# A change to a kernel

A Trainium2 kernel in raw Bass. Each change is traced through the code before it is run; then its result is given, and at the end why.

## The inputs

From the reference program:

~~~python
kernel_name = 'mk_xattn_seq_d2_seqx_r8_9d7c83'
~~~

The reference program's inputs, by name, type and shape:

~~~text
x: float32 [32, 64, 128]
ctx_768: float32 [32, 64, 96]
L0_xattn_Wq1: float32 [128, 1024]
L0_xattn_Wk1: float32 [128, 1024]
L0_xattn_Wv1: float32 [128, 1024]
L0_xattn_Wo1: float32 [1024, 128]
L0_xattn_bo1: float32 [128]
L0_xattn_Wq2: float32 [128, 1024]
L0_xattn_Wk2: float32 [96, 1024]
L0_xattn_Wv2: float32 [96, 1024]
L0_xattn_Wo2: float32 [1024, 128]
L0_xattn_bo2: float32 [128]
L0_xattn_Wp: float32 [128, 1024]
L0_xattn_bp: float32 [1024]
L0_xattn_Wf: float32 [512, 128]
L0_xattn_bf: float32 [128]
L0_xattn_g1: float32 [128]
L0_xattn_b1: float32 [128]
L0_xattn_g2: float32 [128]
L0_xattn_b2: float32 [128]
L0_xattn_g3: float32 [128]
L0_xattn_b3: float32 [128]
L1_xattn_Wq: float32 [128, 128]
L1_xattn_bq: float32 [128]
L1_xattn_Wk: float32 [96, 128]
L1_xattn_bk: float32 [128]
L1_xattn_Wv: float32 [96, 128]
L1_xattn_bv: float32 [128]
L1_xattn_Wo: float32 [128, 128]
L1_xattn_bo: float32 [128]
L1_xattn_ln_g: float32 [128]
L1_xattn_ln_b: float32 [128]
L1_xattn_W1: float32 [128, 512]
L1_xattn_b1: float32 [512]
L1_xattn_W2: float32 [512, 128]
L1_xattn_b2: float32 [128]
~~~

## The kernel

This version passes the check below. Parts that the changes do not touch are left out, as marked.

~~~python
import concourse.bass as bass
from concourse import mybir
from contextlib import ExitStack
F32 = mybir.dt.float32
F32R = mybir.dt.float32r
ACT = mybir.ActivationFunctionType
ALU = mybir.AluOpType
AX = mybir.AxisListType
B, N, D, C = 32, 64, 128, 96
H, DH = 16, 64
H1 = D // H
FF = 4 * D
EPS = 1e-5
ROWS = 128
TILES = B * N // ROWS
T = 2
GB = T * ROWS // N
GR = T * ROWS
GROUPS = TILES // T
PAIRS = H // 2
BANK = 512
SELF, CROSS, GEGLU, CROSS2, FFN = range(5)
PHASES = 5
WITH_CTX = (CROSS, CROSS2)
K_BY_DVE = (3, 4)
Z_BY_ACT = (0, 1, 2)
def copiers(kind, i):
    if kind in ("fa", "fb"):
        return 1, 1
    if kind == "wt":
        return (1, 0) if i % 2 == 0 else (0, 1)
    if kind == "k":
        return (0, 1) if i in K_BY_DVE else (1, 0)
    if kind == "z":
        return (2, 0) if i in Z_BY_ACT else (1, 1)
    if kind in ("x", "qk", "at", "up1"):
        return 1, 0
    return 0, 1
class Step:
    def __init__(self, phase, first, turn=None, turns=1):
        self.phase, self.first, self.turn, self.turns = phase, first, turn, turns
        self.parity = first % 2
    def ahead(self, k):
        if self.first + k < GROUPS:
            return Step(self.phase, self.first + k, self.turn, self.turns)
        assert self.turn is None
        return Step(self.phase + 1, self.first + k - GROUPS) if self.phase + 1 < PHASES else None
    def before(self):
        return Step(self.phase, self.first - 1, self.turn, self.turns) if self.first > 0 else None
    def at(self, scale, offset=0):
        if self.turn is None:
            return self.first * scale + offset
        return self.turn * (2 * scale) + (self.first * scale + offset)
class Counts:
    def __init__(self):
        self.total, self.value, self.uses, self.start = {}, {}, [], {}
        self.fold(SELF)
        self.x(SELF, 0)
        self.x(SELF, 1)
        self.fold(CROSS)
        self.p(SELF, 0)
        for p in range(PHASES):
            for g in range(GROUPS):
                self.group(p, g)
    def tick(self, name, key, n=1):
        self.total[name] = self.total.get(name, 0) + n
        self.value[(name, *key)] = self.total[name]
    def use(self, kind, p, g, i=0):
        self.tick("full", (kind, p, g, i))
        for name, n in zip(("act", "dve"), copiers("up1" if kind == "up" and p == FFN else kind, i)):
            self.tick(name, (kind, p, g, i), n)
        self.uses.append((kind, p, g, i))
    def fold(self, p):
        for kind, n in (("wt", 6), ("fa", 4), ("fb", 4)):
            for i in range(n):
                self.use(kind, p, 0, i)
    def x(self, p, g):
        if p != CROSS2:
            for name in ("stats", "mean", "rstd", "biased"):
                self.tick(name, (p, g))
            if p == FFN:
                self.tick("summed2", (p, g))
        self.tick("normed", (p, g))
        if p != CROSS2:
            self.tick("high", (p, g))
            self.tick("rest", (p, g))
        if p in WITH_CTX:
            self.tick(f"ctx{g % 2}", (p, g), 16)
            self.tick("ctx_turned", (p, g))
        self.use("x", p, g)
    def p(self, p, g):
        for kind, n in {SELF: [("k", 8)], CROSS: [("k", 8)], CROSS2: [("qk", 1), ("v", 1)]}.get(p, [("up", 4)]):
            for i in range(n):
                self.use(kind, p, g, i)
                if kind == "up" and p == GEGLU:
                    self.tick("gelu", (p, g, i))
        if p == CROSS2:
            for t in range(T):
                self.tick("masked", (p, g, t))
    def group(self, p, g):
        self.start[("act", p, g)] = self.total["act"]
        self.start[("dve", p, g)] = self.total["dve"]
        self.start[("uses", p, g)] = len(self.uses)
        one, two = Step(p, g).ahead(1), Step(p, g).ahead(2)
        if p in (SELF, CROSS):
            for t in range(T):
                self.softmax(p, g, t)
            if one.phase != GEGLU:
                self.p(one.phase, one.first)
            for t in range(T):
                for i in range(4):
                    self.use("z", p, g, 4 * t + i)
                self.turned(p, g, t)
                if t == 0:
                    self.tick("out0", (p, g))
            if one.phase == GEGLU:
                self.p(one.phase, one.first)
            self.x(two.phase, two.first)
            self.use("out1", p, g)
        elif p == CROSS2:
            if one.phase == CROSS2:
                self.p(one.phase, one.first)
            self.softmax(p, g, 1)
            if g > 0:
                self.finish(p, g - 1)
            self.turned(p, g, 0)
            if one.phase == CROSS2:
                self.x(two.phase, two.first)
            self.tick("out0", (p, g))
            self.turned(p, g, 1)
            if one.phase == CROSS2:
                self.softmax(one.phase, one.first, 0)
            self.use("out1", p, g)
            for t in range(T):
                self.tick("norm", (p, g, t))
            if one.phase != CROSS2:
                self.x(two.phase, two.first)
                self.p(one.phase, one.first)
                self.finish(p, g)
        else:
            if one:
                self.p(one.phase, one.first)
            if two:
                self.x(two.phase, two.first)
            self.use("down", p, g)
            if one and one.phase == CROSS2:
                self.softmax(one.phase, one.first, 0)
    def softmax(self, p, g, t):
        for name in ("scores", "max", "shifted", "exp"):
            self.tick(name, (p, g, t))
        if p != CROSS2:
            for name in ("sums", "recip", "probs"):
                self.tick(name, (p, g, t))
    def turned(self, p, g, t):
        for c in range(2):
            self.tick("turned", (p, g, t, c))
        self.tick("pt_act", (p, g, t))
        if p != CROSS2:
            self.tick("pt_dve", (p, g, t))
    def finish(self, p, g):
        self.use("at", p, g)
        self.use("wo", p, g)
    def linear(self, of, step):
        v = of(step.first)
        if step.turn is None:
            return v
        per = of(step.first + 2) - v
        for n in range(1, step.turns):
            assert of(step.first + 2 * n) == v + n * per, step
        return step.turn * per + v
    def at(self, name, step, *rest, kind=None):
        head = (name,) if kind is None else (name, kind)
        tail = rest if kind is None else (rest or (0,))
        return self.linear(lambda g: self.value[(*head, step.phase, g, *tail)], step)
    def start_of(self, name, step):
        return self.linear(lambda g: self.start[(name, step.phase, g)], step)
    def bank(self, kind, step, i=0):
        return self.uses.index((kind, step.phase, step.first, i)) % 3
def attention_blocks(nc, w, out):
    cnt = Counts()
    ctx = ExitStack()
    with ctx:
        def sb(name, shape, dt=F32):
            return ctx.enter_context(nc.sbuf_tensor(name, shape, dt))
        def ps(name, shape):
            return ctx.enter_context(nc.psum_tensor(name, shape, F32))
        def sem(name):
            return ctx.enter_context(nc.semaphore(name))
        rows = sb("rows", [ROWS, TILES * D])
        rows2 = sb("rows2", [ROWS, TILES * D])
        ident = sb("ident", [128, 128])
        headmask = sb("headmask", [128, H])
        fold_a = [[sb(f"fold_a{p}{n}", [128, H, D], F32R) for n in "hr"] for p in (SELF, CROSS)]
        fold_b = [[sb(f"fold_b{p}{n}", [128, 2, PAIRS, D], F32R) for n in "hr"] for p in (SELF, CROSS)]
        wp = sb("wp", [D, 2 * FF])
        wp_s = [sb(f"wp_{n}", [D, 2 * FF], F32R) for n in "hr"]
        w1 = sb("w1", [D, FF])
        w1_s = [sb(f"w1_{n}", [D, FF], F32R) for n in "hr"]
        wf = sb("wf", [128, FF // 128, D])
        w2 = sb("w2", [128, FF // 128, D])
        wq1, wo1 = sb("wq1", [D, D]), sb("wo1", [D, D])
        wk1, wv1 = sb("wk1", [C, D]), sb("wv1", [C, D])
        cols = sb("cols", [128, 22])
        bias = sb("bias", [128, 6, D])
        neghalf = sb("neghalf", [128, T])
        seen, seen_act = sb("seen", [ROWS, 1]), sb("seen_act", [ROWS, 1])
        ctx_in = [sb(f"ctx_in{n}", [ROWS, T, C]) for n in range(2)]
        stats = [sb(f"stats{n}", [128, T, 6]) for n in range(2)]
        mv = [sb(f"mv{n}", [128, T, 2]) for n in range(2)]
        veps = [sb(f"veps{n}", [128, T]) for n in range(2)]
        rstd = [sb(f"rstd{n}", [128, T]) for n in range(2)]
        xn = sb("xn", [ROWS, T, D])
        xT = [sb(f"xT{n}", [D, GR]) for n in range(2)]
        cT = [sb(f"cT{n}", [C, GR]) for n in range(2)]
        src = [[sb(f"src{n}{m}", [D, GR], F32R) for m in "hr"] for n in range(2)]
        kt = sb("kt", [D, GB, H, N])
        zt = sb("zt", [128, GB, PAIRS, D])
        pr = [sb(f"pr{t}", [ROWS, H * N]) for t in range(T)]
        mx = sb("mx", [ROWS, T, H])
        sm = sb("sm", [ROWS, T, H])
        rc = sb("rc", [ROWS, T, H])
        pt = [sb(f"pt{t}", [128, PAIRS, ROWS]) for t in range(T)]
        raw = {SELF: {k: zt[:, n, :, :].rearrange("p a d -> p (a d)") for n, k in enumerate("kqvo")},
               CROSS: dict(zip("kqvo", (pr[0][:, :], pr[1][:, :], *(b[:, :, :].rearrange("p a n -> p (a n)") for b in pt))))}
        turned_w = {k: kt[:, n, :, :].rearrange("p h n -> p (h n)").rearrange("p (a k) -> p a k", k=128)
                    for n, k in enumerate("kqv")}
# ... lines 227 to 235 left out
        BIAS = 100
        FIRST_VECTORS = {G1: "L0_xattn_g1", B1_: "L0_xattn_b1", BIAS + BO1: "L0_xattn_bo1"}
        VECTORS = {G2: "L0_xattn_g2", B2_: "L0_xattn_b2", G3: "L0_xattn_g3", B3_: "L0_xattn_b3", G4: "L1_xattn_ln_g",
# ... lines 239 to 244 left out
        full = sem("stage_full")
        act = sem("stage_copied_act")
        dve = sem("stage_copied_dve")
        scores = sem("scores")
        maxed = sem("maxed")
# ... lines 250 to 286 left out
        def row_slice(buf, step, t=0, n=1):
            return buf[:, bass.ds(step.at(T * D, t * D), n * D)]
        def each_group(eng, body, tail_ffn=2):
            for p in range(PHASES):
                lead, tail = (2 if p == CROSS2 else 0), (tail_ffn if p == FFN else 2)
                for g in range(lead):
                    body(Step(p, g))
                turns = (GROUPS - tail - lead) // 2
                with eng.Fori(0, turns) as turn:
                    body(Step(p, lead, turn, turns))
                    body(Step(p, lead + 1, turn, turns))
                for g in range(GROUPS - tail, GROUPS):
                    body(Step(p, g))
        def halves(ap):
            return ap.rearrange("p (h n) -> p h n", n=N)
        def loads_of(p):
            for key, name in zip("kqv", ("Wk", "Wq", "Wv")):
                k = C if p == CROSS and key != "q" else D
                yield key, raw[p][key][0:k, :], w[f"L0_xattn_{name}{p + 1}"]
            yield "o", raw[p]["o"].rearrange("p (a d) -> p a d", d=D), \
                w[f"L0_xattn_Wo{p + 1}"].rearrange("(a p) d -> p a d", p=128)
        def parts(kind, buf, c, e, k):
            if kind == "fa":
                return buf[0:k, 8 * c:8 * c + 8, :].rearrange("p (q e) d -> p q e d", e=2)[:, :, e, :]
            return buf[0:k, e, 4 * c:4 * c + 4, :]
        def key_copy(s, i):
            bank = stage[cnt.bank("k", s, i)]
            return (kt[:, :, 2 * i:2 * i + 2, :].rearrange("p b h n -> p h b n"),
                    bank[:, :].rearrange("p (h b n) -> p h b n", h=2, b=GB))
        def value_copy(s, i, b):
            t, e, c = i // 4, i // 2 % 2, i % 2
            bank = stage[cnt.bank("z", s, i)]
            return (zt[64 * e:64 * e + 64, 2 * t + b, 4 * c:4 * c + 4, :],
                    bank[64 * b:64 * b + 64, :].rearrange("p (a d) -> p a d", a=4))
        block = ctx.enter_context(nc.Block())
        @block.sync
        def _(sp):
            x = w["x"].rearrange("b n d -> (b n) d").rearrange("(t p) d -> p t d", p=ROWS)
            def load_rows(q):
                n = TILES // 4
                sp.dma_start(rows[:, q * n * D:(q + 1) * n * D].rearrange("p (t d) -> p t d", d=D),
                             x[:, q * n:(q + 1) * n, :]).then_inc(loaded_rows[q > 0], 16)
            def load_vector(dst, name, signal):
                if dst < BIAS:
                    v = w[name].rearrange("(c p) -> p c", p=128)
                    with nc.allow_non_contiguous_dma(reason="vectors of at most 1024 values"):
                        sp.dma_start(cols[:, dst:dst + v.shape[1]], v).then_inc(signal, 16)
                else:
                    sp.dma_start(bias[:, dst - BIAS, :], w[name][None, :].to_broadcast([128, D])).then_inc(signal, 16)
            for key, dst, s in loads_of(SELF):
                sp.dma_start(dst, s).then_inc(loaded_w[SELF][key], 16)
            load_rows(0)
            for dst, name in FIRST_VECTORS.items():
                load_vector(dst, name, loaded_first)
            for key, dst, s in loads_of(CROSS):
                sp.dma_start(dst, s).then_inc(loaded_w[CROSS][key], 16)
            for q in range(1, 4):
                load_rows(q)
            for dst, name in VECTORS.items():
                load_vector(dst, name, loaded_small)
            for dst, s in ((wp[:, :], w["L0_xattn_Wp"]), (w1[:, :], w["L1_xattn_W1"]),
                           (wf[:, :, :], w["L0_xattn_Wf"].rearrange("(a p) d -> p a d", p=128)),
                           (w2[:, :, :], w["L1_xattn_W2"].rearrange("(a p) d -> p a d", p=128)),
                           (wq1[:, :], w["L1_xattn_Wq"]), (wk1[:, :], w["L1_xattn_Wk"]),
                           (wv1[:, :], w["L1_xattn_Wv"]), (wo1[:, :], w["L1_xattn_Wo"])):
                sp.dma_start(dst, s).then_inc(loaded_ffn, 16)
            c = w["ctx_768"].rearrange("b n d -> (b n) d").rearrange("(t p) d -> p t d", p=ROWS)
            def load_ctx(step):
                sp.dma_start(ctx_in[step.parity][:, :, :],
                             c[:, bass.ds(step.at(T), T), :]).then_inc(ctx_loaded[step.parity], 16)
            for p in WITH_CTX:
                for g in range(2):
                    if p == CROSS2:
                        sp.wait_ge(ctx_turned, cnt.at("ctx_turned", Step(CROSS, GROUPS - 2 + g)))
                    load_ctx(Step(p, g))
                with sp.Fori(0, GROUPS // 2 - 1) as turn:
                    for g in range(2):
                        sp.wait_ge(ctx_turned, cnt.at("ctx_turned", Step(p, g, turn, GROUPS // 2 - 1)))
                        load_ctx(Step(p, g + 2, turn, GROUPS // 2 - 1))
            o = out.rearrange("b n d -> (b n) d").rearrange("(t p) d -> p t d", p=ROWS)
            def store(step):
                sp.wait_ge(dve, cnt.at("dve", step, kind="down"))
                sp.dma_start(o[:, bass.ds(step.at(T), T), :],
                             row_slice(rows2, step, 0, T).rearrange("p (t d) -> p t d", d=D)).then_inc(stored, 16)
            with sp.Fori(0, GROUPS // 2 - 1) as turn:
                store(Step(FFN, 0, turn, GROUPS // 2 - 1))
                store(Step(FFN, 1, turn, GROUPS // 2 - 1))
            store(Step(FFN, GROUPS - 2))
            store(Step(FFN, GROUPS - 1))
            sp.wait_ge(stored, 16 * GROUPS)
        @block.tensor
        def _(pe):
            def stage_for(kind, step, i=0):
                n = cnt.uses.index((kind, step.phase, step.first, i))
                return n, stage[n % 3]
            def wait_stage(n, group):
                if group is not None:
                    into = n - cnt.start[("uses", group.phase, group.first)]
                    if into == 2:
                        pe.wait_ge(dve, cnt.start_of("dve", group))
                    if into < 3:
                        return
# ... lines 389 to 393 left out
                if a:
                    pe.wait_ge(act, cnt.at("act", Step(p, g, turn, turns), i, kind=kind))
                if v:
                    pe.wait_ge(dve, cnt.at("dve", Step(p, g, turn, turns), i, kind=kind))
            def three(dst, weights, moving, start=True):
                (wh, wr), (mh, mr) = weights, moving
                nc.tensor.matmul(dst, wh, mh, start=start, stop=False)
                nc.tensor.matmul(dst, wh, mr, start=False, stop=False)
                return nc.tensor.matmul(dst, wr, mh, start=False, stop=True)
            def fold(p):
                s0 = Step(p, 0)
                for m, key in enumerate("kqv"):
                    k = C if p == CROSS and key != "q" else D
                    pe.wait_ge(loaded_w[p][key], 16)
                    for c in range(2):
                        n, bank = stage_for("wt", s0, 2 * m + c)
                        wait_stage(n, None)
                        for q in range(4):
                            last = nc.tensor.transpose(bank[:, q * 128:q * 128 + k],
                                                       raw[p][key][0:k, (4 * c + q) * 128:(4 * c + q + 1) * 128],
                                                       ident[0:k, 0:k])
                        last.then_inc(full, 1)
                pe.wait_ge(act, cnt.at("act", s0, 4, kind="wt"))
                pe.wait_ge(dve, cnt.at("dve", s0, 5, kind="wt"))
                k = kdim[p]
                for i in range(4):
                    c, e = divmod(i, 2)
                    n, bank = stage_for("fa", s0, i)
                    wait_stage(n, None)
                    for q in range(4):
                        last = nc.tensor.matmul(bank[0:k, q * D:(q + 1) * D],
                                                turned_w["k"][64 * e:64 * e + 64, 4 * c + q, 0:k],
                                                turned_w["q"][64 * e:64 * e + 64, 4 * c + q, :], start=True, stop=True)
                    last.then_inc(full, 1)
                pe.wait_ge(loaded_w[p]["o"], 16)
                for i in range(4):
                    c, e = divmod(i, 2)
                    n, bank = stage_for("fb", s0, i)
                    wait_stage(n, None)
                    for q in range(4):
                        last = nc.tensor.matmul(bank[0:k, q * D:(q + 1) * D],
                                                turned_w["v"][64 * e:64 * e + 64, 4 * c + q, 0:k],
                                                raw[p]["o"][64 * e:64 * e + 64, (4 * c + q) * D:(4 * c + q + 1) * D],
                                                start=True, stop=True)
                    last.then_inc(full, 1)
            def x_step(s, group):
                n, bank = stage_for("x", s)
                wait_stage(n, group)
                pe.wait_ge(normed, cnt.at("normed", s))
                if s.phase in WITH_CTX:
                    pe.wait_ge(ctx_loaded[s.parity], cnt.at(f"ctx{s.parity}", s))
                    for t in range(T):
                        last = nc.tensor.transpose(bank[0:C, GR + t * ROWS:GR + (t + 1) * ROWS],
                                                   ctx_in[s.parity][:, t, :], ident[:, :])
                    last.then_inc(ctx_turned, 1)
                for t in range(T):
                    last = nc.tensor.transpose(bank[:, t * ROWS:(t + 1) * ROWS], xn[:, t, :], ident[:, :])
                last.then_inc(full, 1)
            def p_step(s, group):
                par = s.parity
                if s.phase != CROSS2:
                    pe.wait_ge(rest, cnt.at("rest", s))
                if s.phase in (SELF, CROSS):
                    k = kdim[s.phase]
                    if s.phase == SELF and group is None:
                        pe.wait_ge(act, cnt.at("act", Step(SELF, 0), 3, kind="fb"))
                        pe.wait_ge(dve, cnt.at("dve", Step(SELF, 0), 3, kind="fb"))
                    for i in range(8):
                        n, bank = stage_for("k", s, i)
                        wait_stage(n, group)
                        for e in range(2):
                            last = three(bank[:, e * GR:(e + 1) * GR],
                                         [m[0:k, 2 * i + e, :] for m in fold_a[s.phase]],
                                         [m[0:k, :] for m in src[par]])
                        last.then_inc(full, 1)
                elif s.phase == CROSS2:
                    n, bank = stage_for("qk", s)
                    wait_stage(n, group)
                    nc.tensor.matmul(bank[:, 0:GR], wq1[:, :], xT[par][:, :], start=True, stop=True)
                    nc.tensor.matmul(bank[:, GR:2 * GR], wk1[:, :], cT[par][:, :], start=True, stop=True)\
                        .then_inc(full, 1)
                    n, bank = stage_for("v", s)
                    wait_stage(n, group)
                    for t in range(T):
                        last = nc.tensor.matmul(bank[:, t * D:(t + 1) * D], cT[par][:, t * ROWS:(t + 1) * ROWS],
                                                wv1[:, :], start=True, stop=True)
                    last.then_inc(full, 1)
                else:
                    if s.turn is None and s.first == 0:
                        pe.wait_ge(rest_w, 1 if s.phase == GEGLU else 2)
                    for i in range(4):
                        n, bank = stage_for("up", s, i)
                        wait_stage(n, group)
                        if s.phase == GEGLU:
                            three(bank[:, 0:GR], [m[:, i * 128:(i + 1) * 128] for m in wp_s], [m[:, :] for m in src[par]])
                            last = three(bank[:, GR:2 * GR], [m[:, FF + i * 128:FF + (i + 1) * 128] for m in wp_s],
                                         [m[:, :] for m in src[par]])
                        else:
                            last = three(bank[:, 0:GR], [m[:, i * 128:(i + 1) * 128] for m in w1_s],
                                         [m[:, :] for m in src[par]])
                        last.then_inc(full, 1)
            def scores_step(s, t):
                if s.phase == CROSS2:
                    pe.wait_ge(masked, cnt.at("masked", s, t))
                stat = (qT if s.phase == CROSS2 else xT)[s.parity]
                for c in range(2):
                    for b in range(2):
                        last = nc.tensor.matmul(scp[64 * b:64 * b + 64, 2 * t + c, :],
                                                stat[:, (2 * t + b) * N:(2 * t + b + 1) * N],
                                                kt[:, 2 * t + b, 8 * c:8 * c + 8, :], start=True, stop=True)
                last.then_inc(scores, 1)
            def z_step(s, banks):
                k = kdim[s.phase]
                for i in banks:
                    t, e, c = i // 4, i // 2 % 2, i % 2
                    n, bank = stage_for("z", s, i)
                    wait_stage(n, s)
                    last = three(bank[:, :], [m[0:k, t * ROWS:(t + 1) * ROWS] for m in src[s.parity]],
                                 [m[0:k, e, 4 * c:4 * c + 4, :] for m in fold_b[s.phase]])
                    last.then_inc(full, 1)
            def turn_step(s, t):
                if s.phase == CROSS2:
                    pe.wait_ge(exped, cnt.at("exp", s, t))
                else:
                    pe.wait_ge(probs, cnt.at("probs", s, t))
                for c in range(2):
                    for q in range(4):
                        a = 4 * c + q
                        last = nc.tensor.transpose(scp[:, 2 * t + c, q * 128:(q + 1) * 128],
                                                   pr[t][:, a * 128:(a + 1) * 128], ident[:, :])
                    last.then_inc(turned, 1)
            def out_step(s, t):
                if t == 0:
                    bank, done = out0p, out0
                else:
                    n, bank = stage_for("out1", s)
                    wait_stage(n, s)
                    done = full
                pe.wait_ge(pt_act, cnt.at("pt_act", s, t))
                if s.phase != CROSS2:
                    pe.wait_ge(pt_dve, cnt.at("pt_dve", s, t))
                for a in range(PAIRS):
                    if s.phase != CROSS2 and a % 4 == 0:
                        i = 4 * t + 2 + a // 4
                        pe.wait_ge(act, cnt.at("act", s, i, kind="z"))
                        pe.wait_ge(dve, cnt.at("dve", s, i, kind="z"))
                    for b in range(2):
                        if s.phase == CROSS2:
                            v = 2 * (H1 + 1)
                            last = nc.tensor.matmul(bank[64 * b:64 * b + 64, a * v:(a + 1) * v],
                                                    pt[t][:, a, 64 * b:64 * b + 64],
                                                    vb[s.parity][:, 2 * t + b, a, :], start=True, stop=True)
                        else:
                            last = nc.tensor.matmul(bank[64 * b:64 * b + 64, 0:D], pt[t][:, a, 64 * b:64 * b + 64],
                                                    zt[:, 2 * t + b, a, :], start=(a == 0), stop=(a == PAIRS - 1))
                last.then_inc(done, 1)
            def at_step(s, group):
                n, bank = stage_for("at", s)
                wait_stage(n, group)
                pe.wait_ge(dve, cnt.at("dve", s, kind="out1"))
                for t in range(T):
                    last = nc.tensor.transpose(bank[:, t * ROWS:(t + 1) * ROWS], att[:, t, :], ident[:, :])
                last.then_inc(full, 1)
            def wo_step(s, group):
                n, bank = stage_for("wo", s)
                wait_stage(n, group)
                pe.wait_ge(act, cnt.at("act", s, kind="at"))
                for t in range(T):
                    last = nc.tensor.matmul(bank[:, t * D:(t + 1) * D], attT[:, t * ROWS:(t + 1) * ROWS],
                                            wo1[:, :], start=True, stop=True)
                last.then_inc(full, 1)
            def group(s):
                one, two = s.ahead(1), s.ahead(2)
                pe.wait_ge(act, cnt.start_of("act", s))
                pe.wait_ge(dve, cnt.start_of("dve", s) - 1)
                if s.phase in (SELF, CROSS):
                    scores_step(s, 0)
                    scores_step(s, 1)
                    if one.phase != GEGLU:
                        p_step(one, s)
                    z_step(s, (0, 1, 2))
                    turn_step(s, 0)
                    z_step(s, (3,))
                    out_step(s, 0)
                    z_step(s, (4, 5, 6))
                    turn_step(s, 1)
                    z_step(s, (7,))
                    if one.phase == GEGLU:
                        p_step(one, s)
                    x_step(two, s)
                    out_step(s, 1)
                elif s.phase == CROSS2:
                    before, last = s.before(), one.phase != CROSS2
                    if not last:
                        p_step(one, s)
                    scores_step(s, 1)
                    if before:
                        at_step(before, s)
                    turn_step(s, 0)
                    if before:
                        wo_step(before, s)
                    if not last:
                        x_step(two, s)
                    out_step(s, 0)
                    turn_step(s, 1)
                    if not last:
                        scores_step(one, 0)
                    out_step(s, 1)
                    if last:
                        x_step(two, s)
                        p_step(one, s)
                        at_step(s, s)
                        wo_step(s, s)
                else:
                    if one:
                        p_step(one, s)
                    if two:
                        x_step(two, s)
                    n, bank = stage_for("down", s)
                    wait_stage(n, s)
                    wd = wf if s.phase == GEGLU else w2
                    for t in range(T):
                        for i in range(FF // 128):
                            last = nc.tensor.matmul(bank[:, t * D:(t + 1) * D],
                                                    hid[s.parity][:, i, t * ROWS:(t + 1) * ROWS], wd[:, i, :],
                                                    start=(i == 0), stop=(i == FF // 128 - 1))
                    last.then_inc(full, 1)
                    if one and one.phase == CROSS2:
                        scores_step(one, 0)
            pe.wait_ge(made_ident, 2)
            fold(SELF)
            x_step(Step(SELF, 0), None)
            x_step(Step(SELF, 1), None)
            fold(CROSS)
            p_step(Step(SELF, 0), None)
            pe.wait_ge(loaded_ffn, 16 * 8)
            each_group(pe, group)
        @block.scalar
        def _(sc):
            def copy(dst, s):
                return nc.scalar.activation(dst, s, ACT.Copy)
            def fold(p):
                s0, k = Step(p, 0), kdim[p]
                for m, key in enumerate("kqv"):
                    kk = k if key != "q" else D
                    sc.wait_ge(full, cnt.at("full", s0, 2 * m, kind="wt"))
                    bank = stage[cnt.bank("wt", s0, 2 * m)]
                    copy(turned_w[key][:, 0:4, 0:kk],
                         bank[:, :].rearrange("p (q k) -> p q k", q=4)[:, :, 0:kk]).then_inc(act, 1)
                for kind, dst in (("fa", fold_a[p]), ("fb", fold_b[p])):
                    for i in range(4):
                        c, e = divmod(i, 2)
                        sc.wait_ge(full, cnt.at("full", s0, i, kind=kind))
                        bank = stage[cnt.bank(kind, s0, i)]
                        copy(parts(kind, dst[0], c, e, k),
                             bank[0:k, :].rearrange("p (q d) -> p q d", q=4)).then_inc(act, 1)
            def x_step(s):
                sc.wait_ge(full, cnt.at("full", s, kind="x"))
                bank = stage[cnt.bank("x", s)]
                if s.phase == CROSS2:
                    last = copy(xT[s.parity][:, :], bank[:, 0:GR])
                else:
                    g = {SELF: G1, CROSS: G2, GEGLU: G3, FFN: G4}[s.phase]
                    last = nc.scalar.activation(xT[s.parity][:, :], bank[:, 0:GR], ACT.Identity,
                                                scale=cols[:, g:g + 1], bias=cols[:, g + 1:g + 2])
                if s.phase in WITH_CTX:
                    last = copy(cT[s.parity][:, :], bank[0:C, GR:2 * GR])
                last.then_inc(act, 1)
                if s.phase == CROSS2:
                    return
                k = C if s.phase == CROSS else D
                sc.wait_ge(act, cnt.at("act", s, kind="x"))
                copy(src[s.parity][0][0:k, :], (cT if s.phase == CROSS else xT)[s.parity][:, :]).then_inc(high, 1)
            def p_step(s, which=None):
                par = s.parity
                if s.phase in (SELF, CROSS):
                    for i in which:
                        if i in K_BY_DVE:
                            continue
                        sc.wait_ge(full, cnt.at("full", s, i, kind="k"))
                        copy(*key_copy(s, i)).then_inc(act, 1)
                elif s.phase == CROSS2:
                    sc.wait_ge(full, cnt.at("full", s, kind="qk"))
                    bank = stage[cnt.bank("qk", s)]
                    nc.scalar.activation(qT[par][:, :], bank[:, 0:GR], ACT.Identity, bias=cols[:, BQ:BQ + 1])
                    nc.scalar.activation(kT[par][:, :], bank[:, GR:2 * GR], ACT.Identity,
                                         bias=cols[:, BK:BK + 1]).then_inc(act, 1)
                else:
                    for i in range(4):
                        sc.wait_ge(full, cnt.at("full", s, i, kind="up"))
                        bank = stage[cnt.bank("up", s, i)]
                        if s.phase == GEGLU:
                            if i >= 2:
                                sc.wait_ge(dve, cnt.at("dve", s, i - 2, kind="up"))
                            nc.scalar.activation(ge[i % 2][:, :], bank[:, GR:2 * GR], ACT.Gelu,
                                                 bias=cols[:, BP + 4 + i:BP + 5 + i]).then_inc(gelued, 1)
                        else:
                            nc.scalar.activation(hid[par][:, i, :], bank[:, 0:GR], ACT.Gelu,
                                                 bias=cols[:, BF1 + i:BF1 + i + 1]).then_inc(act, 1)
            def exp_step(s, t):
                sc.wait_ge(shifted, cnt.at("shifted", s, t))
                nc.scalar.activation(pr[t][:, :], pr[t][:, :], ACT.Exp, scale=scale[s.phase]).then_inc(exped, 1)
            def pt_step(s, t):
                banks = 2 if s.phase == CROSS2 else 1
                for c in range(banks):
                    sc.wait_ge(turned, cnt.at("turned", s, t, c))
                    last = copy(pt[t][:, 4 * c:4 * c + 4, :],
                                scp[:, 2 * t + c, :].rearrange("p (q n) -> p q n", q=4))
                last.then_inc(pt_act, 1)
            def z_step(s, banks):
                for i in banks:
                    sc.wait_ge(full, cnt.at("full", s, i, kind="z"))
                    for b in range(2 if i in Z_BY_ACT else 1):
                        copy(*value_copy(s, i, b)).then_inc(act, 1)
            def at_step(s):
                sc.wait_ge(full, cnt.at("full", s, kind="at"))
                copy(attT[:, :], stage[cnt.bank("at", s)][:, 0:GR]).then_inc(act, 1)
            def group(s):
                one, two = s.ahead(1), s.ahead(2)
                if s.phase in (SELF, CROSS):
                    exp_step(s, 0)
                    if one.phase == GEGLU:
                        z_step(s, (0,))
                        exp_step(s, 1)
                        z_step(s, (1, 2))
                    else:
                        p_step(one, range(4))
                        exp_step(s, 1)
                        p_step(one, range(4, 8))
                        z_step(s, (0, 1, 2))
                    pt_step(s, 0)
                    z_step(s, (3, 4, 5, 6))
                    pt_step(s, 1)
                    z_step(s, (7,))
                    if one.phase == GEGLU:
                        p_step(one)
                    x_step(two)
                elif s.phase == CROSS2:
                    before, last = s.before(), one.phase != CROSS2
                    if not last:
                        p_step(one)
                    exp_step(s, 0)
                    if before:
                        at_step(before)
                    pt_step(s, 0)
                    if not last:
                        x_step(two)
                    exp_step(s, 1)
                    pt_step(s, 1)
                    if last:
                        x_step(two)
                        p_step(one)
                        at_step(s)
                else:
                    if one:
                        p_step(one)
                    if two:
                        x_step(two)
            sc.wait_ge(made_ident, 2)
            nc.scalar.activation(seen_act[:, :], ident[:, 0:1], ACT.Exp)
            fold(SELF)
            sc.wait_ge(loaded_first, 16 * len(FIRST_VECTORS))
            x_step(Step(SELF, 0))
            x_step(Step(SELF, 1))
            fold(CROSS)
            p_step(Step(SELF, 0), range(8))
            sc.wait_ge(loaded_ffn, 16 * 8)
            copy(wp_s[0][:, :], wp[:, :]).then_inc(high_w, 1)
            copy(w1_s[0][:, :], w1[:, :]).then_inc(high_w, 1)
            sc.wait_ge(loaded_small, 16 * len(VECTORS))
            each_group(sc, group)
        @block.vector
        def _(ve):
            def fold_turn(p):
                s0, k = Step(p, 0), kdim[p]
                for m, key in enumerate("kqv"):
                    kk = k if key != "q" else D
                    ve.wait_ge(full, cnt.at("full", s0, 2 * m + 1, kind="wt"))
                    bank = stage[cnt.bank("wt", s0, 2 * m + 1)]
                    nc.vector.tensor_copy(turned_w[key][:, 4:8, 0:kk],
                                          bank[:, :].rearrange("p (q k) -> p q k", q=4)[:, :, 0:kk]).then_inc(dve, 1)
            def fold_rest(p, kind, dst):
                s0, k = Step(p, 0), kdim[p]
                for i in range(4):
                    c, e = divmod(i, 2)
                    ve.wait_ge(act, cnt.at("act", s0, i, kind=kind))
                    bank = stage[cnt.bank(kind, s0, i)]
                    nc.vector.tensor_tensor(parts(kind, dst[1], c, e, k),
                                            bank[0:k, :].rearrange("p (q d) -> p q d", q=4),
                                            parts(kind, dst[0].bitcast(F32), c, e, k), ALU.subtract).then_inc(dve, 1)
            def stats_step(s):
                buf = rows2 if s.phase == FFN else rows
                for t in range(T):
                    last = nc.vector.bn_stats(stats[s.parity][:, t, :], row_slice(buf, s, t))
                last.then_inc(stated, 1)
                ve.wait_ge(stated, cnt.at("stats", s))
                nc.vector.tensor_copy(seen[:, :], stats[s.parity][:, T - 1, 0:1])
                for t in range(T):
                    last = nc.vector.bn_aggr(mv[s.parity][:, t, :], stats[s.parity][:, t, :])
                last.then_inc(meaned, 1)
                ve.wait_ge(meaned, cnt.at("mean", s))
                nc.vector.tensor_scalar(veps[s.parity][:, :], mv[s.parity][:, :, 1], EPS, None, ALU.add)\
                    .then_inc(epsed, 1)
            def norm_step(s):
                if s.phase == CROSS2:
                    nc.vector.tensor_copy(xn[:, :, :], row_slice(rows, s, 0, T).rearrange("p (t d) -> p t d", t=T))\
                        .then_inc(normed, 1)
                    return
                ve.wait_ge(rooted, cnt.at("rstd", s))
                buf = rows2 if s.phase == FFN else rows
                for t in range(T):
                    last = nc.vector.tensor_scalar(xn[:, t, :], row_slice(buf, s, t), mv[s.parity][:, t, 0:1],
                                                   rstd[s.parity][:, t:t + 1], ALU.subtract, ALU.mult)
                last.then_inc(normed, 1)
            def p_step(s, which=range(4)):
                par = s.parity
                if s.phase in (SELF, CROSS):
                    for i in K_BY_DVE:
                        ve.wait_ge(full, cnt.at("full", s, i, kind="k"))
                        nc.vector.tensor_copy(*key_copy(s, i)).then_inc(dve, 1)
                elif s.phase == CROSS2 and which[0] == 0:
                    ve.wait_ge(full, cnt.at("full", s, kind="v"))
                    bank = stage[cnt.bank("v", s)]
                    for t in range(T):
                        for b in range(2):
                            for e in range(2):
                                h = slice(64 * b, 64 * b + 64)
                                v = bank[h, t * D:(t + 1) * D].rearrange("p (a e d) -> p a e d", e=2, d=H1)[:, :, e, :]
                                vv = bias[h, BV, :].rearrange("p (a e d) -> p a e d", e=2, d=H1)[:, :, e, :]
                                last = nc.vector.tensor_tensor(
                                    vb[par][64 * e:64 * e + 64, 2 * t + b, :, e * (H1 + 1):e * (H1 + 1) + H1],
                                    v, vv, ALU.add)
                    last.then_inc(dve, 1)
                elif s.phase == GEGLU:
                    for i in which:
                        ve.wait_ge(gelued, cnt.at("gelu", s, i))
                        bank = stage[cnt.bank("up", s, i)]
                        nc.vector.scalar_tensor_tensor(hid[par][:, i, :], bank[:, 0:GR], cols[:, BP + i:BP + i + 1],
                                                       ge[i % 2][:, :], op0=ALU.add, op1=ALU.mult).then_inc(dve, 1)
            def max_step(s, t):
                ve.wait_ge(scores, cnt.at("scores", s, t))
                sc3 = scp[:, 2 * t:2 * t + 2, :].rearrange("p c (h n) -> p (c h) n", n=N)
                nc.vector.tensor_reduce(mx[:, t, :], sc3, AX.X, ALU.max).then_inc(maxed, 1)
                ve.wait_ge(maxed, cnt.at("max", s, t))
                nc.vector.tensor_tensor(halves(pr[t][:, :]), sc3, mx[:, t, :, None].to_broadcast([ROWS, H, N]),
                                        ALU.subtract).then_inc(shifted, 1)
            def sum_step(s, t):
                ve.wait_ge(exped, cnt.at("exp", s, t))
                nc.vector.tensor_reduce(sm[:, t, :], halves(pr[t][:, :]), AX.X, ALU.add).then_inc(summed, 1)
                ve.wait_ge(summed, cnt.at("sums", s, t))
                nc.vector.reciprocal(rc[:, t, :], sm[:, t, :]).then_inc(recip, 1)
            def z_step(s, banks):
                for i in banks:
                    if i not in Z_BY_ACT:
                        ve.wait_ge(full, cnt.at("full", s, i, kind="z"))
                        nc.vector.tensor_copy(*value_copy(s, i, 1)).then_inc(dve, 1)
            def pt_step(s, t):
                ve.wait_ge(turned, cnt.at("turned", s, t, 1))
                nc.vector.tensor_copy(pt[t][:, 4:8, :],
                                      scp[:, 2 * t + 1, :].rearrange("p (q n) -> p q n", q=4)).then_inc(pt_dve, 1)
            def out_step(s, t):
# ... lines 855 to 860 left out
                if s.phase == CROSS2:
# ... lines 862 to 866 left out
                    if t == 1:
                        last.then_inc(dve, 1)
                else:
                    r = row_slice(rows, s, t)
                    last = nc.vector.tensor_tensor(r, bank[:, 0:D], r, ALU.add)
                    if t == 1:
                        last.then_inc(dve, 1)
            def wo_step(s):
                ve.wait_ge(full, cnt.at("full", s, kind="wo"))
                bank = stage[cnt.bank("wo", s)]
                nc.vector.tensor_tensor(row_slice(rows2, s, 0, T).rearrange("p (t d) -> p t d", t=T),
                                        bank[:, 0:GR].rearrange("p (t d) -> p t d", t=T),
                                        bias[:, None, BO3, :].to_broadcast([ROWS, T, D]), ALU.add).then_inc(dve, 1)
            def group(s):
                one, two = s.ahead(1), s.ahead(2)
# ... lines 882 to 920 left out
                else:
# ... lines 922 to 937 left out
                    r = row_slice(rows if s.phase == GEGLU else rows2, s, 0, T)
                    nc.vector.tensor_tensor(r, bank[:, 0:GR], r, ALU.add).then_inc(dve, 1)
            fold_turn(SELF)
            ve.wait_ge(loaded_rows[0], 16)
# ... lines 942 to 976 left out
            def rstd_step(s):
                gp.wait_ge(epsed, cnt.at("rstd", s))
                nc.gpsimd.tensor_tensor(rstd[s.parity][:, :], veps[s.parity][:, :], neghalf[:, :], ALU.pow)\
                    .then_inc(rooted, 1)
# ... lines 981 to 993 left out
            def rest_step(s):
                if s.phase == CROSS2:
                    return
                k = C if s.phase == CROSS else D
                gp.wait_ge(high, cnt.at("high", s))
                hp, rp = src[s.parity]
                nc.gpsimd.tensor_tensor(rp[0:k, :], (cT if s.phase == CROSS else xT)[s.parity][:, :],
                                        hp.bitcast(F32)[0:k, :], ALU.subtract).then_inc(rest, 1)
            def mask_step(s, group):
                gp.wait_ge(act, cnt.at("act", s, kind="qk"))
                for t in range(T):
                    if group.phase == CROSS2:
                        gp.wait_ge(scores, cnt.at("scores", group, t))
                    for b in (2 * t, 2 * t + 1):
                        last = nc.gpsimd.tensor_tensor(kt[:, b, :, :],
                                                       kT[s.parity][:, None, b * N:(b + 1) * N].to_broadcast([D, H, N]),
                                                       headmask[:, :, None].to_broadcast([D, H, N]), ALU.mult)
                    last.then_inc(masked, 1)
# ... lines 1012 to 1046 left out
_OUTS = [((B, N, D), "float32")]
def kernel(**inputs):
# ... lines 1049 to 1054 left out
    for name, value in inputs.items():
        a = _np.ascontiguousarray(value)
        arrays[f"in_{name}_dram"] = a
        aps[name] = nc.dram_tensor(f"in_{name}_dram", a.shape, _mybir.dt.from_np(a.dtype), kind="ExternalInput").ap()
    outs = [nc.dram_tensor(f"out_{i}_dram", shape, _mybir.dt.from_np(_np.dtype(dtype)), kind="ExternalOutput").ap()
# ... lines 1060 to 1064 left out
~~~

## The check

Each version is built for the chip and then run in the instruction-level simulator with its race detector on. The run must end, and the outputs must be finite and agree with the reference within bounds. A version can fail by a data race, a semaphore race, a deadlock, NaN or inf, wrong values, a read of memory that it has not written, or a refusal by the build. The simulator fills memory that was never written with NaN and refuses most reads of bytes that still belong to an earlier tile.

## Change 1, to the kernel above

~~~diff
--- before.py
+++ after.py
@@ -22,8 +22,8 @@
 SELF, CROSS, GEGLU, CROSS2, FFN = range(5)
 PHASES = 5
 WITH_CTX = (CROSS, CROSS2)
-K_BY_DVE = (3, 4)
-Z_BY_ACT = (0, 1, 2)
+K_BY_DVE = (4, 5)
+Z_BY_ACT = (0, 4)
 def copiers(kind, i):
     if kind in ("fa", "fb"):
         return 1, 1
~~~

### Trace

1. The diff has one hunk with two constants.
 - `K_BY_DVE` goes from (3, 4) to (4, 5). It touches key copies k3 and k5, stage banks, `kt`, and the counts of `act` and `dve`.
 - `Z_BY_ACT` goes from (0, 1, 2) to (0, 4). It touches the halves b=1 of z1, z2 and z4, `zt`, and the same two counts.

2. Does the arithmetic follow the constants? `copiers` gives k: (0, 1) for 4, 5 and (1, 0) otherwise. A p step has 6 act ticks and 2 dve ticks, as before. For z, 0 and 4 give (2, 0) and six others give (1, 1): act 2+1+1+1+2+1+1+1 = 10, dve 6. Before, it was 11 and 5. Scalar runs `for b in range(2 if i in Z_BY_ACT else 1)`, which increments ten times. Vector `z_step` increments once per index outside the tuple. Both sides read the same names, so the printed code agrees with the table.

3. Does increment order match count order? The table ticks k0..k7, then z0..z7, then x and out1. Scalar issues k0-3, exp, k6, k7 (4 and 5 skipped), z0-2, pt, z3-6, pt, z7, x. The order is the same. Vector `for i in K_BY_DVE` issues 4 then 5, which is ascending. In loops, `linear` needs a constant increment per two groups; each group adds the same totals, so the first, middle and last trips keep it.

4. Does PE reuse a stage bank early? Uses rotate mod 3: k6 reuses k3's bank, k7 reuses k4's, k8 would be z0 on k5's, and z4 and z5 reuse those of z1 and z2. The printed tail of `wait_stage` waits on `act` if a and on `dve` if v. For z1 and z2 both are now nonzero, so both engines are awaited; for k3 only act. How a and v are obtained is partly left out. At a group start, `start_of("dve") - 1` omits only the final out1 tick, and the third use waits for it; the last dve tick remains out1.

5. Can the key copies deadlock? Scalar's `p_step(one, range(4))` now also awaits k3, whose bank needs only k0, copied earlier by scalar. Vector needs k4 (after k1) and k5 (after k2), both copied before `exp_step(s, 1)`. Even if vector copied keys before its second max, k5 would be reachable: scalar would not yet depend on exp 1. k7 needs k4 from vector. No cycle comes from these edges.

6. Are the z values complete before the output matmuls? `i = 4 * t + 2 + a // 4` waits on both semaphores at z2, z3, then z6, z7. For t=0, a=0, reads of `zt[:, 0:2, 0:4]` need z0 and z2: dve at z2 includes z1 and z2. For t=1, a=0, they need z4 and z6: act at z6 includes both halves of z4. A zero dve tick at z4 still records a value in `tick`. Covered.

7. Could a moved copy overwrite `zt` while an earlier group reads it? z1 writes `zt[0:64, 1, 4:8]`, z2 writes `zt[64:128, 1, 0:4]`. The former readers are the previous out0 matmuls. Vector waits on `full` for z1, and the Trainium skill's TensorE page says matmuls complete in program order, so those reads precede the signal.

8. Are the copies legal and free of PSUM collision? For z1, ACT reads bank partitions 0-63 and DVE 64-127: different quadrants, which the PSUM page allows together. Each copy has one fp32 PSUM input and an SBUF output. Moving the b=1 half from partitions 64-127 to 0-63 for e=0 was already done by vector for z4.

9. k5 now written by vector: `kt[:, :, 10:12, :]`, after `full`, hence after the old scores matmuls. The next group starts with waits covering every key tick. For `p_step(Step(SELF, 0))`, the fold matmuls reading `turned_w` precede it on PE.

10. Does vector ever visit z1 and z2? Its SELF/CROSS calls are within the omitted lines 882 to 920. `z_step(s, banks)` filters with `if i not in Z_BY_ACT`, a test with a purpose where the lists include scalar's banks. Lists beginning at 3 would leave z1's half uncopied and stop PE. The printed lines do not decide this.

11. No fault appears in the printed lines. The riskiest new access is vector's write of z1 and z2 into `zt`; `ve.wait_ge(full, cnt.at("full", s, i, kind="z"))` orders it after old readers, and out_step's dve wait before new ones. The forecast is a pass, with the hidden bank lists as the remaining hang risk.

Verdict before the run: it passes the check (chance of passing: 80 in 100).

### Result

The version failed with a data race.

~~~text
RaceCondition: Single-core race (core 0)
READ(kt) without proper synchronization with prior op WRITE(kt) which is DVE instruction #40, but this READ is only synchronized with DVE instructions through #39.
Prior Instruction I-3945 : DVE TensorCopy wait:S[stage_full]>=36 out=[dt.float32@kt_set+640:[[4096, 128], [64, 2], [1024, 4], [1, 64]]] in=[dt.float32@stage2_set:[[512, 128], [1, 512]]]  update:S[stage_copied_dve]++1
Current Instruction I-457 :  PE Matmult out=[dt.float32@scp_set+512:[[2048, 64], [1, 512]]] in=[dt.float32@kt_set+512:[[4096, 128], [1, 512]], dt.float32@xT0_set:[[256, 128], [1, 64]]] start_tensor_calc=True stop_tensor_calc=True tile_size=(128, 64) tile_position=(0, 0) 
~~~

## Trying a fix

The write is DVE's copy of k5: `stage_full` 36 is 14 + 2 + 14 uses plus k0 to k5, and offset 640 is head 10. The PE read at `kt` + 512 is the first scores matmul over heads 8 to 15. `group` waits for `start_of("dve", s) - 1`, which suits a final out1 tick, but before SELF group 0 the last tick is a key copy; step 4 missed this. Formerly that was k4, awaited when k7 reused its bank. `K_BY_DVE = (4, 5)` makes it k5, whose bank k8 would reuse. Group 0's first `p_step` use would also overwrite k5's bank, since `into < 3` returns without a new wait. A repair can supply the missing tick before the loop; removing `- 1` would delay every group until out1.

~~~diff
--- before.py
+++ after.py
@@ -627,4 +627,5 @@
             fold(CROSS)
             p_step(Step(SELF, 0), None)
+            pe.wait_ge(dve, cnt.start_of("dve", Step(SELF, 0)))
             pe.wait_ge(loaded_ffn, 16 * 8)
             each_group(pe, group)
~~~

The wait puts k5 before both the first scores and the reuse of its stage bank. DVE needs only `full` at 36 for k5, which PE has already signalled, so no cycle is added and no count changes. Later groups end in out1, down or wo, after the key ticks, so the `- 1` stays sound there. The remaining risk is vector's left-out bank lists: if they omit z1 or z2, PE will likely hang at z4. Chance of passing: 77 in 100.

The patched version passed the check.

The pass confirms that k5 was the missing tick; the patched version was not run on a chip. The wait cures the fault and keeps both constants, giving up only overlap of k5's copy with PE's start of group 0. "every group until out1" is false: some would wait for down or wo, and SELF group 0 for k5. "hang at z4" guessed at left-out lists: `out_step(s, 0)` would stop PE earlier.

## Why change 1 failed

The deciding rule comes from the code: `start_of("dve", s) - 1` is sound only where the omitted tick is one that PE awaits elsewhere before it needs that copy. For k4 a bank reuse did so; for k5 nothing did. A chip is exposed too: the Trainium skill's architecture page says that engines synchronize only through semaphores, so PE could read old `kt` bytes there (not run).

The trace in hindsight. Step 4 went wrong at "the last dve tick remains out1": SELF 0 has no earlier group, and `self.p(SELF, 0)` runs just before it. Step 9 repeated this as "waits covering every key tick", which fails for SELF 0's own keys. Step 11's "No fault appears in the printed lines" falls with them: `Counts.__init__` and PE's group-start wait are both printed. Listing the ticks of `Counts.__init__` up to the first group would have shown it.

Step 4 also called the use after k7 z0. That holds for keys made inside a group, but after SELF 0's own keys, which are made before the first group, it is k0 of SELF 1, because `p_step(one, s)` precedes `z_step` in group SELF 0. The message names only `kt`; by the code the bank was exposed as well, and the added wait covers both.

The doubt in step 10 about vector's z lists is settled by the pass: the patched version keeps `Z_BY_ACT = (0, 4)`, and PE could not have got through `out_step(s, 0)` without vector's copies of z1 and z2.

To carry over. When copies move between engines, recount each group-start wait that subtracts a tick, the very first group included, and name which copy is the omitted tick and whether another wait, such as one for a bank reuse, covers it before its data or its bank is needed.
